# A change to a kernel

A Trainium2 kernel in raw Bass for eight cores. Each change is traced through the code before it is run; then its result is given, and at the end why.

## The inputs

From the reference program:

~~~python
kernel_name = 'mk_adj_preln_d4_adj_r2_cc2d4e'
~~~

The reference program's inputs, by name, type and shape, before any split over the cores:

~~~text
x: float32 [8, 1024, 128]
adj: float32 [8, 1024, 1024]
L0_gnn_eps: float32 [1]
L0_gnn_W1: float32 [128, 256]
L0_gnn_b1: float32 [256]
L0_gnn_W2: float32 [256, 128]
L0_gnn_b2: float32 [128]
L1_gnn_W: float32 [128, 128]
L1_gnn_b: float32 [128]
L2_gnn_W_q: float32 [128, 128]
L2_gnn_W_k: float32 [128, 128]
L2_gnn_W_v: float32 [128, 128]
L2_gnn_W_e: float32 [8, 1]
L2_gnn_W_o: float32 [128, 128]
L3_gnn_W: float32 [4, 128, 128]
L3_gnn_w1: float32 [4, 128]
L3_gnn_b1: float32 [4]
L3_gnn_w2: float32 [4, 128]
L3_gnn_b2: float32 [4]
L3_gnn_alpha: float32 [4]
L3_gnn_bias: float32 [4, 128]
~~~

## The kernel

This version passes the check below. Parts that the changes do not touch are left out, as marked.

~~~python
from contextlib import ExitStack
import numpy as np
import concourse.bass as bass
from concourse import mybir
F32 = mybir.dt.float32
BF16 = mybir.dt.bfloat16
I32 = mybir.dt.int32
ALU = mybir.AluOpType
ACT = mybir.ActivationFunctionType
AX = mybir.AxisListType
P = 128
MASKED = -1.0e30
PENALTY = 1.0e9
LN_EPS = 1e-5
TINY = 1e-20
LEAK = 0.2
def graph_layers(nc, x_in, adj_rows, adj_cols, early_in, late_in, w3_rows_in, out, scratch, shifts, rho_row, sizes):
    _, T, D = x_in.shape
    N = T * P
    C1, H, H3 = sizes["hidden"] // P, sizes["heads"], sizes["gat_heads"]
    HD = D // H
    HALF = 512
    NH = N // HALF
    PARTS = 3
    KS = 6 * HD
    RING = 8
    SCALE = float(HD) ** -0.5
    HT = T // 2
    LN_ACT = T - 2
    WARM = (10, 14, 20, 14, 4, 18, 3)
    assert D == P and NH == 2 and H == 8 and T == 8 and H3 == 4
    uses, count = {}, [0] * 4
    def use(unit, *key):
        uses[key] = (unit, count[unit])
        count[unit] += 1
    use(0, "agg", 0)
    use(1, "hid", 0)
    use(0, "hid", 1)
    use(1, "mlp", 0)
    use(0, "mlp", 1)
    use(2, "amax")
    use(1, "agg", 1)
    use(0, "lin1", 0)
    use(1, "lin1", 1)
    use(2, "hT", 2)
    use(3, "q")
    use(0, "k")
    use(1, "v")
    DIRECT = 2
    MAX_ORDER = [0, 2, 3, 4, 1, 5, 6, 7]
    for h in range(H):
        for i, t in enumerate(MAX_ORDER):
            use((h * T + i + 2) % 4, "max", h, t)
        if h == 5:
            use(2, "maxT", 0)
    use(3, "maxT", 1)
    FOLDS = 6
    fold_order = []
    for h in range(H):
        fold_order += [(h - 1, 1), (h - 1, 2), (h, 0), (h - 1, 3), (h - 1, 4), (h - 1, 5)] if h else [(h, 0)]
    fold_order += [(H - 1, step) for step in range(1, FOLDS)]
    use(2, "pv", 0)
    use(3, "pv", 1)
    BLOCKS = [(j, g) for j in range(T) for g in range(2)]
    HG = H // 2
    for j, g in BLOCKS:
        for h in range(HG * g, HG * g + HG):
            use(h % 2, "score", j, h)
    for k in range(NH):
        use(k, "oN", k)
    for k in range(NH):
        use(2 + k, "oT", k)
    for k in range(NH):
        use(k, "wo", k)
    use(2, "hT", 3)
    use(3, "f12")
    use(2, "f2t")
    use(2, "f2b")
    use(2, "ca")
    for t in range(T):
        use((t + 1) % 2, "fts", t)
    use(3, "rho")
    for c in range(T // 2):
        use(3, "base", c)
    for h in range(H3):
        use(h % 2, "acc", h)
    VW = P + 1
    ACC_W = VW + 1
    ACC_PARTS = [(0, 1, 2), (3, 4, 5), (6, 7)]
    with ExitStack() as ctx:
        def sb(name, shape, dt=F32):
            return ctx.enter_context(nc.sbuf_tensor(name, shape, dt))
        def sem(name):
            return ctx.enter_context(nc.semaphore(name))
        U = [ctx.enter_context(nc.psum_tensor(f"U{i}", [P, N], F32)) for i in range(4)]
        fields = {}
        def pack(tensor, widths):
            at = 0
            for name, width in widths.items():
                fields[name] = tensor[:, at:at + width]
                at += width
            assert at == tensor.shape[1]
# ... lines 103 to 124 left out
        mask0 = sb("mask0", [P, N], BF16)
        kh = [adjB[:, h, N:2 * N] for h in range(H)]
        maskN = [mask0[:, :]] + [adjB[:, t - 1, 0:N] for t in range(1, T)]
        val, expo, elu_total = adjN[:, 4, :], adjN[:, 5, :], adjN[:, 6, :]
# ... lines 129 to 133 left out
        stacks = sb("stacks", [P, 2 * H * N], BF16)
        qs = stacks[:, 0:H * N].rearrange("p (h n) -> p h n", h=H)
        ks = stacks[:, H * N:].rearrange("p (h n) -> p h n", h=H)
        s32 = stacks[:, :].bitcast(F32)
        V_END = T * H3 * VW
# ... lines 139 to 146 left out
        misc = sb("misc", [P, 3 * N])
        parts = misc[:, :].bitcast(BF16).rearrange("p (s k n) -> p s k n", s=2, k=PARTS)
        va = sb("va", [P, T, H, 32])
        xin = sb("xin", [P, T, P])
# ... lines 151 to 158 left out
        RD = len(rd)
# ... lines 160 to 178 left out
        setup_pool = sem("setup_pool")
        setup_dve = sem("setup_dve")
        u12_ready = sem("u12_ready")
        w3a_ready = sem("w3a_ready")
        rows_in = [sem(f"rows_in{i}") for i in range(T)]
        cols_in = [sem(f"cols_in{i}") for i in range(T)]
        adj_max = sem("adj_max")
        adj_sum = sem("adj_sum")
        plain_sum = sem("plain_sum")
        mask_ready = sem("mask_ready")
        x_based = sem("x_based")
        x_stored = sem("x_stored")
        out_ready = sem("out_ready")
        full = [sem(f"full{i}") for i in range(4)]
        free = [sem(f"free{i}") for i in range(4)]
        own_dve = sem("own_dve")
        passed = sem("passed")
        mneg_ready = sem("mneg_ready")
        ln_var = sem("ln_var")
        ln_rstd = sem("ln_rstd")
        ln_coef = sem("ln_coef")
        h_ready = sem("h_ready")
        h_rest = sem("h_rest")
        deg_ok = sem("deg_ok")
        deg_power = sem("deg_power")
        parts_own = sem("parts_own")
        parts_ready = sem("parts_ready")
        parts_out = sem("parts_out")
        k_head = sem("k_head")
        stacked = sem("stacked")
        folded = sem("folded")
        shift_out = sem("shift_out")
        shift_in = [sem(f"shift_in{c}") for c in range(2)]
        half_out = sem("half_out")
        ones_row = sem("ones_row")
        m0_ready = sem("m0_ready")
        pm_ready = sem("pm_ready")
        pm_used = sem("pm_used")
        weights = sem("weights")
        pv_half = sem("pv_half")
        tile_used = sem("tile_used")
        f2_part = sem("f2_part")
        rho_small = sem("rho_small")
        rho_clipped = sem("rho_clipped")
        rho_out = sem("rho_out")
        rho_in = [sem(f"rho_in{h}") for h in range(H3)]
        decays = sem("decays")
        d_ready = sem("d_ready")
        k_ready = sem("k_ready")
        hb_ready = sem("hb_ready")
        rd_ready = sem("rd_ready")
        mixed = sem("mixed")
        ones_col = sem("ones_col")
        acc_part = sem("acc_part")
        val_ready = sem("val_ready")
        exp_ready = sem("exp_ready")
        elu_done = sem("elu_done")
        block = ctx.enter_context(nc.Block())
        def wait_full(eng, *key):
            u, n = uses[key]
            eng.wait_ge(full[u], n + 1)
            return U[u]
        def wait_free(*key):
            u, n = uses[key]
            nc.tensor.wait_ge(free[u], n + 1)
            return U[u]
        def wait_read(eng, *key):
            u, n = uses[key]
            eng.wait_ge(free[u], n + 2)
        def wait_fold(eng, h, step):
            eng.wait_ge(folded, fold_order.index((h, step)) + 1)
        def apart(eng):
            eng.sem_inc(passed, 1)
        def wait_normalised(eng, i, t):
            if t < LN_ACT:
                eng.wait_ge(h_ready, i * LN_ACT + t + 1)
            else:
                eng.wait_ge(h_rest, i + 1)
        def freed(ins, *key):
            return ins.then_inc(free[uses[key][0]], 1)
        def filled(ins, *key):
            return ins.then_inc(full[uses[key][0]], 1)
        E0 = T * H
        W0 = T * H + T
        def sums_of(h, part):
            u, at = (U[h % 2], (part[0] // 3) * HALF) if part[0] < 6 else (U[2], (h % 2) * HALF)
            return u[:, at:at + len(part) * ACC_W].rearrange("p (t c) -> p t c", c=ACC_W)[:, :, P]
        def acc_of(h, t):
            if t < 6:
                at = (t // 3) * HALF + (t % 3) * ACC_W
                return U[h % 2][:, at:at + VW]
            at = (h % 2) * HALF + (t - 6) * ACC_W
            return U[2][:, at:at + VW]
        @block.sync
        def _(sp):
            for k in range(2):
                c = slice(k * HT, (k + 1) * HT)
                sp.dma_start(xin[:, c, :], x_in[:, c, :]).then_inc(x_loaded[k], 16)
            sp.dma_start(early[:, :], early_in).then_inc(early_loaded, 16)
            for t in range(T):
                sp.dma_start(adjT[:, t, :], adj_cols[t]).then_inc(cols_in[t], 16)
            for t in range(T):
                sp.dma_start(adjN[:, t, :], adj_rows[t]).then_inc(rows_in[t], 16)
            sp.dma_start(late[:, :], late_in).then_inc(late_loaded, 16)
            sp.dma_start(ring[:, 2, :], w3_rows_in).then_inc(w3v_loaded, 16)
            for s in range(2):
                sp.wait_ge(parts_ready, s + 1)
                sp.dma_start(scratch[s].rearrange("k r n -> r k n"), parts[:, s, :, :]).then_inc(parts_out, 16)
            sp.wait_ge(parts_out, 32)
            for s, dst in ((0, qs), (1, ks)):
                src = scratch[s].rearrange("k (h d) n -> k d h n", h=H)
                order = (0, 0, 0, 1, 1, 2) if s == 0 else (0, 1, 2, 0, 1, 0)
                for i, k in enumerate(order):
                    sp.dma_start(dst[i * HD:(i + 1) * HD, :, :], src[k]).then_inc(stacked, 16)
            for c in range(2):
                wait_read(sp, "maxT", c)
                sp.dma_start(shifts[c * 4 * N:(c + 1) * 4 * N].rearrange("(k p) -> k p", p=P), mrow[:, c, :]).then_inc(shift_out, 16)
                sp.wait_ge(shift_out, 16 * c + 16)
                sp.dma_start(qs[KS:KS + 1, 4 * c:4 * c + 4, :].rearrange("a h n -> a (h n)"),
                             shifts[c * 4 * N:(c + 1) * 4 * N].unsqueeze(0)).then_inc(shift_in[c], 16)
            wait_read(sp, "rho")
            sp.dma_start(rho_row.rearrange("(k p) -> k p", p=P), rho_rows).then_inc(rho_out, 16)
            sp.wait_ge(rho_out, 16)
            for h in range(H3):
                sp.dma_start(rho[h], rho_row[h * N:(h + 1) * N].unsqueeze(0).to_broadcast([P, N])).then_inc(rho_in[h], 16)
            for k, part in enumerate(ACC_PARTS):
                c = slice(part[0], part[-1] + 1)
                sp.wait_ge(out_ready, k + 1)
                sp.dma_start(out[:, c, :], elu_total.rearrange("p (t d) -> p t d", t=T)[:, c, :]).then_inc(x_stored, 16)
            sp.wait_ge(x_stored, len(ACC_PARTS) * 16)
        @block.gpsimd
        def _(pool):
            nc.gpsimd.memset(ident[:, :], 0.0).then_inc(setup_pool, 1)
            nc.gpsimd.memset(one, 1.0).then_inc(setup_pool, 1)
            nc.gpsimd.memset(mhalf, -0.5).then_inc(setup_pool, 1)
            nc.gpsimd.memset(minus_one, -1.0).then_inc(setup_pool, 1)
            pool.wait_ge(setup_pool, 4)
            nc.gpsimd.affine_select(out=ident[:, :], in_=ident[:, :], compare_op=ALU.not_equal, fill=1.0,
                                    base=0, pattern=[[-1, P]], channel_multiplier=1).then_inc(setup_pool, 1)
            pool.wait_ge(setup_pool, 5)
            def norm(k, between=None):
                for half in range(2):
                    c = slice(half * HT, half * HT + HT)
                    pool.wait_ge(ln_var, 2 * k + half + 1)
                    nc.gpsimd.tensor_tensor(rstd[:, c], ve[:, c], mhalf[:, c], ALU.pow).then_inc(ln_rstd, 1)
                    if half == 0 and between:
                        between()
            def degree_power(k):
                c = slice(k * HT, (k + 1) * HT)
                pool.wait_ge(deg_ok, k + 1)
                nc.gpsimd.tensor_tensor(dpos[:, c], degc[:, c], mhalf[:, c], ALU.pow).then_inc(deg_power, 1)
            norm(0)
            pool.wait_ge(ln_rstd, 2)
            nc.gpsimd.memset(ks[KS:KS + 1, :, :], 1.0).then_inc(ones_row, 1)
            pool.wait_ge(ones_row, 1)
            wait_normalised(pool, 0, LN_ACT - 1)
# ... lines 335 to 338 left out
            norm(2)
            for s, (name, src) in enumerate((("q", tmpT), ("k", m0))):
                wait_read(pool, name)
                nc.gpsimd.tensor_tensor(src[:, :], src[:, :], parts[:, s, 0, :], ALU.subtract).then_inc(parts_own, 1)
                pool.wait_ge(parts_own, 2 * s + 1)
                apart(pool)
                nc.gpsimd.tensor_copy(parts[:, s, 1, :], src[:, :]).then_inc(parts_own, 1)
                pool.wait_ge(parts_own, 2 * s + 2)
                nc.gpsimd.tensor_tensor(parts[:, s, 2, :], src[:, :], parts[:, s, 1, :], ALU.subtract).then_inc(parts_ready, 1)
            for j in range(T):
                if j:
                    pool.wait_ge(pm_ready, j)
                else:
                    pool.wait_ge(parts_ready, 2)
                apart(pool)
# ... lines 354 to 373 left out
        def _(act):
            def normalise(k, src):
                for t in range(LN_ACT):
                    if t % HT == 0:
                        act.wait_ge(ln_coef, 2 * k + t // HT + 1)
                    nc.scalar.activation(hN[:, t, :], src[:, t, :], ACT.Relu, bias=nm[:, t:t + 1],
                                         scale=rstd[:, t:t + 1]).then_inc(h_ready, 1)
            def to_sbuf(dst, *key):
                u = wait_full(act, *key)
                freed(nc.scalar.activation(dst, u[:, :], ACT.Copy), *key)
            def to_sbuf_halves(dst, *key):
                u = wait_full(act, *key)
                nc.scalar.activation(dst[:, 0:HALF], u[:, 0:HALF], ACT.Copy).then_inc(half_out, 1)
                freed(nc.scalar.activation(dst[:, HALF:N], u[:, HALF:N], ACT.Copy), *key)
            def row_sum(t):
                act.wait_ge(rows_in[t], 16)
                nc.scalar.activation(dump, adjN[:, t, :], ACT.Copy, accum_out=asum[:, t:t + 1]).then_inc(plain_sum, 1)
                act.wait_ge(plain_sum, t + 1)
            def exp_sum(t):
                act.wait_ge(adj_max, t + 1)
                nc.scalar.activation(dump, adjN[:, t, :], ACT.Exp, bias=namax[:, t:t + 1],
                                     accum_out=esum[:, t:t + 1]).then_inc(adj_sum, 1)
                act.wait_ge(adj_sum, t + 1)
            def shift_row(c):
                u = wait_full(act, "maxT", c)
                freed(nc.scalar.activation(mrow[:, c, :], u[0:4 * T, 0:P], ACT.Copy), "maxT", c)
            normalise(0, xin)
            for t in range(3):
                row_sum(t)
            to_sbuf_halves(tmpT, "agg", 0)
            row_sum(3)
            act.wait_ge(early_loaded, 16)
            for c in range(C1):
                u = wait_full(act, "hid", c)
                freed(nc.scalar.activation(hid[:, c, :], u[:, :], ACT.Relu, bias=b1c[:, c:c + 1]), "hid", c)
            for t in range(HT, T):
                row_sum(t)
            to_sbuf(amT[:, :], "amax")
            normalise(1, x)
            for t in range(T):
                exp_sum(t)
            to_sbuf_halves(tmpT, "agg", 1)
            nc.scalar.activation(va[:, :, :, HD:32], one.unsqueeze(1).unsqueeze(1).to_broadcast([P, T, H, 32 - HD]), ACT.Copy)
            normalise(2, x)
            to_sbuf_halves(hT, "hT", 2)
            u = wait_full(act, "q")
            nc.scalar.activation(parts[:, 0, 0, :], u[:, :], ACT.Copy, scale=SCALE)
            freed(nc.scalar.activation(tmpT[:, :], u[:, :], ACT.Copy, scale=SCALE), "q")
            u = wait_full(act, "v")
            freed(nc.scalar.activation(va[:, :, :, 0:HD], u[:, :].rearrange("p (t h d) -> p t h d", t=T, h=H), ACT.Copy), "v")
            for h in range(H):
                if h >= 2:
                    wait_fold(act, h - 2, FOLDS - 1)
                for t in MAX_ORDER:
                    if t >= DIRECT:
                        to_sbuf(folds[:, h % 2, t - DIRECT, :], "max", h, t)
                if h == 5:
                    shift_row(0)
            shift_row(1)
            for b, (j, g) in enumerate(BLOCKS):
                for h4 in range(HG):
                    n = b * HG + h4
                    wait_read(act, "score", j, HG * g + h4)
                    nc.scalar.activation(ring[:, n % RING, :], ring[:, n % RING, :], ACT.Exp).then_inc(weights, 1)
            for k in range(NH):
                u = wait_full(act, "pv", 1)
                c = slice(k * HALF, (k + 1) * HALF)
                ins = nc.scalar.activation(hT[:, c], u[:, c], ACT.Copy)
                if k == 0:
                    ins.then_inc(pv_half, 1)
                else:
                    freed(ins, "pv", 1)
            def exp_adj(j):
                act.wait_ge(d_ready, j + 1)
                act.wait_ge(tile_used, E0 + j - RING + 1)
                nc.scalar.activation(ring[:, j, :], adjT[:, j, :], ACT.Exp).then_inc(weights, 1)
            def penalty(j):
                act.wait_ge(weights, E0 + j + 1)
                nc.scalar.activation(adjT[:, j, :], adjT[:, j, :], ACT.Exp, scale=PENALTY).then_inc(k_ready, 1)
            exp_adj(0)
            for k in range(NH):
                u = wait_full(act, "oT", k)
                freed(nc.scalar.activation(hT[:, k * HALF:(k + 1) * HALF], u[:, 0:HALF], ACT.Copy), "oT", k)
            for j in range(1, 4):
                exp_adj(j)
            normalise(3, x)
            to_sbuf_halves(hT, "hT", 3)
            for j in range(4, T):
                exp_adj(j)
            nc.scalar.activation(vals[:, :, :, P], one.unsqueeze(1).to_broadcast([P, T, H3]), ACT.Copy).then_inc(ones_col, 1)
            wait_read(act, "f2b")
            nc.scalar.activation(td[:, :, :], f2m[:, :, :], ACT.Exp)
            nc.scalar.activation(dj[:, :, :], f2m[:, :, :], ACT.Exp, scale=LEAK).then_inc(decays, 1)
            nc.scalar.activation(rhoN[:, :, :].rearrange("p h t -> p t h"), f1x[:, :, :], ACT.Exp, scale=-(1.0 - LEAK)).then_inc(rho_small, 1)
            penalty(0)
            u = wait_full(act, "rho")
            freed(nc.scalar.activation(rho_rows, u[0:H3 * T, 0:P], ACT.Copy), "rho")
            for j in range(1, T):
                penalty(j)
            def scaled_rho(h, j):
                n = h * T + j
                if n >= RD:
                    act.wait_ge(mixed, n - RD + 1)
                else:
                    act.wait_ge(decays, 1)
                if j == 0:
                    act.wait_ge(rho_in[h], 16)
                nc.scalar.activation(rd[n % RD], rho[h], ACT.Copy, scale=dj[:, j, h:h + 1]).then_inc(rd_ready, 1)
            def elu_exp(h):
                act.wait_ge(val_ready, h + 1)
                if h:
                    act.wait_ge(elu_done, h)
                nc.scalar.activation(expo, val, ACT.Exp, bias=minus_one).then_inc(exp_ready, 1)
            for h in range(H3):
                for j in range(T):
# ... lines 489 to 491 left out
                    if h == 0 and j == 3:
                        act.wait_ge(tile_used, W0)
                        freed(nc.scalar.activation(caT[:, :], U[2][:, :], ACT.Copy), "ca")
            h = H3 - 1
            elu_exp(h - 1)
            act.wait_ge(elu_done, h)
            for k, part in enumerate(ACC_PARTS):
                c = slice(part[0] * P, (part[-1] + 1) * P)
                act.wait_ge(val_ready, h + 1 + k)
                nc.scalar.activation(expo[:, c], val[:, c], ACT.Exp, bias=minus_one).then_inc(exp_ready, 1)
        @block.tensor
        def _(pe):
            for i in range(4):
                pe.sem_inc(free[i], 1)
            pe.wait_ge(setup_pool, 5)
            def half(ap, i):
                return ap[:, i * HALF:(i + 1) * HALF]
            def halves(u, lhsT, rhs, second=None):
                for i in range(NH):
                    if i and second:
                        second()
                    last = pe.matmul(half(u, i), lhsT, half(rhs, i), start=True, stop=True)
                return last
            def made(*key):
                wait_read(pe, *key)
            def half_made(i):
                pe.wait_ge(half_out, i + 1)
            def aggregate(i, diag):
                u = wait_free("agg", i)
                for m in range(T):
                    if i == 0:
                        pe.wait_ge(cols_in[m], 16)
                    wait_normalised(pe, i, m)
                    for k in range(NH):
                        pe.matmul(half(u, k), hN[:, m, :], half(adjT[:, m, :], k), start=(m == 0), stop=False, skip_group_check=True)
                    last = pe.matmul(u[:, m * P:(m + 1) * P], hN[:, m, :], diag, start=False, stop=(m == T - 1), skip_group_check=True)
                filled(last, "agg", i)
            def features_up(k, *key):
                u = wait_free(*key)
                for t in range(T):
                    if t == HT:
                        keep_clock(WARM[4])
                    wait_normalised(pe, k, t)
                    last = pe.transpose(u[:, t * P:(t + 1) * P], hN[:, t, :], ident[:, :])
                filled(last, *key)
            def keep_clock(count):
                for _ in range(count):
                    pe.matmul(U[3][:, 0:P], ident[:, :], ident[:, :], start=True, stop=True)
            keep_clock(WARM[0])
            pe.wait_ge(setup_dve, 1)
# ... lines 542 to 544 left out
            for c in range(C1):
                u = wait_free("hid", c)
                filled(halves(u, w1[:, c * P:(c + 1) * P], tmpT, None if c else lambda: made("agg", 0)), "hid", c)
            for k in range(2):
                for c in range(C1):
# ... lines 550 to 552 left out
                    for t in range(HT):
                        n = k * HT + t
                        last = pe.matmul(u[:, t * P:(t + 1) * P], hid[:, c, n * P:(n + 1) * P], w2[:, c, :],
                                         start=(c == 0 and t == 0), stop=(c == C1 - 1), skip_group_check=True)
                filled(last, "mlp", k)
            u = wait_free("amax")
# ... lines 559 to 563 left out
            aggregate(1, ident[:, :])
            pe.wait_ge(late_loaded, 16)
            half_made(1)
            for k in range(2):
                u = wait_free("lin1", k)
                if k:
                    made("agg", 1)
                for t in range(HT):
                    n = k * HT + t
                    last = pe.matmul(u[:, t * P:(t + 1) * P], tmpT[:, n * P:(n + 1) * P], wT[:, 0, :], start=True, stop=True)
                filled(last, "lin1", k)
            keep_clock(WARM[2])
            features_up(2, "hT", 2)
            half_made(2)
            u = wait_free("k")
            filled(halves(u, wT[:, 2, :], hT, lambda: made("hT", 2)), "k")
            u = wait_free("q")
            filled(halves(u, wT[:, 1, :], hT), "q")
            u = wait_free("v")
            for t in range(T):
                last = pe.matmul(u[:, t * P:(t + 1) * P], hT[:, t * P:(t + 1) * P], wT[:, 3, :], start=True, stop=True)
            filled(last, "v")
            def turn_shifts(c):
                u = wait_free("maxT", c)
                pe.wait_ge(mneg_ready, c + 1)
                apart(pe)
                filled(pe.transpose(u[0:4 * T, 0:P], mneg[:, 4 * c:4 * c + 4, :].rearrange("p h t -> p (h t)"), ident[:, :]), "maxT", c)
            made("q")
            for h in range(H):
                pe.wait_ge(k_head, h + 1)
                for t in MAX_ORDER:
                    u = wait_free("max", h, t)
                    for i in range(NH):
                        last = pe.matmul(half(u, i), parts[:, 0, 0, t * P:(t + 1) * P], half(kh[h], i), start=True, stop=t < DIRECT)
                    if t >= DIRECT:
                        if h == 0:
                            pe.wait_ge(mask_ready, t + 1)
                        for i in range(NH):
                            last = pe.matmul(half(u, i), identB[:, :], half(maskN[t], i), start=False, stop=True)
                    filled(last, "max", h, t)
                if h == 5:
                    turn_shifts(0)
            def attend(b, k):
                j, g = BLOCKS[b]
                pv = U[uses["pv", g][0]]
                if k == 0:
                    pe.wait_ge(weights, (b + 1) * HG)
                for h4 in range(HG):
                    last = pe.matmul(pv[32 * h4:32 * h4 + 32, k * HALF:(k + 1) * HALF], va[:, j, HG * g + h4, :],
                                     half(ring[:, (b * HG + h4) % RING, :], k),
                                     start=(j == 0), stop=(j == T - 1), tile_position=(0, 32 * h4), skip_group_check=True)
                if k == 1:
                    last.then_inc(tile_used, HG)
            pe.wait_ge(stacked, 192)
            pe.wait_ge(ones_row, 1)
            made("v")
            wait_free("pv", 0)
            for b, (j, g) in enumerate(BLOCKS):
                if j == 0:
                    pe.wait_ge(shift_in[g], 16)
                for h4 in range(HG):
                    h = HG * g + h4
                    u = wait_free("score", j, h)
                    filled(halves(u, ks[0:KS + 1, h, j * P:(j + 1) * P], qs[0:KS + 1, h, :]), "score", j, h)
                    if (b, h4) == (0, 1):
                        wait_free("maxT", 1)
                        keep_clock(WARM[5])
                        turn_shifts(1)
                    if (b, h4) == (0, 2):
                        wait_free("pv", 1)
                    if (b, h4) in ((0, 2), (0, 3), (1, 0), (1, 1)):
                        keep_clock(WARM[6])
                    if b and h4 >= 2:
                        attend(b - 1, h4 - 2)
            pe.wait_ge(tile_used, T * H - HG)
            pe.sem_inc(full[uses["pv", 0][0]], 1)
            attend(len(BLOCKS) - 1, 0)
            attend(len(BLOCKS) - 1, 1)
            pe.wait_ge(tile_used, T * H)
            pe.sem_inc(full[uses["pv", 1][0]], 1)
            for k in range(NH):
                u = wait_free("oN", k)
                for g, src in ((0, tmpT), (1, hT)):
                    if k == 0 and g == 1:
                        pe.wait_ge(pv_half, 1)
                    else:
                        made("pv", g)
                    for t in range(HT):
                        n = k * HT + t
                        last = pe.transpose(u[:, g * HALF + t * P:g * HALF + (t + 1) * P], src[:, n * P:(n + 1) * P], ident[:, :])
                filled(last, "oN", k)
            for k in range(NH):
# ... lines 656 to 660 left out
            for k in range(NH):
                u = wait_free("wo", k)
                made("oT", k)
                for t in range(HT):
                    n = k * HT + t
                    last = pe.matmul(u[:, t * P:(t + 1) * P], hT[:, n * P:(n + 1) * P], wT[:, 4, :], start=True, stop=True)
                filled(last, "wo", k)
            keep_clock(WARM[3])
            features_up(3, "hT", 3)
            half_made(3)
            def softmax_adj(j):
                u = wait_free("ca") if j == 0 else U[uses[("ca",)][0]]
                pe.wait_ge(weights, E0 + j + 1)
                for k in range(NH):
                    last = pe.matmul(half(u, k), hN[:, j, :], half(ring[:, j, :], k), start=(j == 0), stop=(j == T - 1),
                                     skip_group_check=True)
                last.then_inc(tile_used, 1)
            def features(t):
                u = wait_free("fts", t)
                filled(pe.matmul(u[:, 0:H3 * P], hT[:, t * P:(t + 1) * P], fields["w3"], start=True, stop=True), "fts", t)
            u = wait_free("f12")
            pe.wait_ge(u12_ready, 1)
            for t in range(T):
                if t == HT:
                    made("hT", 3)
                last = pe.matmul(u[:, t * 2 * H3:(t + 1) * 2 * H3], hT[:, t * P:(t + 1) * P], u12[:, :, :].rearrange("p k h -> p (k h)"),
                                 start=True, stop=True)
            filled(last, "f12")
            features(0)
# ... lines 690 to 693 left out
            u = wait_free("f2b")
            filled(pe.matmul(u[:, 0:H3], f2top.to_broadcast([H3, P]), ident[0:H3, 0:H3], start=True, stop=True), "f2b")
            for t in range(2, 4):
                softmax_adj(t - 2)
# ... lines 698 to 706 left out
            def base(c):
                u = wait_free("base", c)
                made("ca")
                pe.wait_ge(w3a_ready, 1)
                for i in range(2):
                    t = 2 * c + i
                    last = pe.matmul(half(u, i), caT[:, t * P:(t + 1) * P], w3a, start=True, stop=True)
                filled(last, "base", c)
            def weigh(h, j, t):
                return pe.matmul(acc_of(h, t), ring[:, j, t * P:(t + 1) * P], vals[:, j, h, :],
                                 start=(j == 0 and t in (0, 3, 6)), stop=(j == T - 1), skip_group_check=True)
            LAST_J = 5
            pe.wait_ge(ones_col, 1)
            for h in range(H3):
                wait_free("acc", h)
                for j in range(LAST_J if h == H3 - 1 else T):
                    pe.wait_ge(mixed, h * T + j + 1)
                    for t in range(T):
                        if j == 0 and t == 6:
                            if h < 2:
                                made("ca")
                            else:
                                pe.wait_ge(val_ready, h - 1)
                        last = weigh(h, j, t)
# ... lines 731 to 740 left out
        def _(dve):
            V = nc.vector
            steps = [0]
            def own(ins):
                steps[0] += 1
                ins.then_inc(own_dve, 1)
                dve.wait_ge(own_dve, steps[0])
            def own_freed(ins, *key):
                freed(ins, *key)
                wait_read(dve, *key)
            def layer_norm(i, src, ready=None, with_degree=False):
                def coefficients(k):
                    c = slice(k * HT, k * HT + HT)
                    dve.wait_ge(ln_rstd, 2 * i + k + 1)
                    if with_degree:
                        dve.wait_ge(deg_power, k + 1)
                        own(V.tensor_tensor(dinv[:, c], deg[:, c], dpos[:, c], ALU.mult))
                        own(V.tensor_tensor(rstd[:, c], rstd[:, c], dinv[:, c], ALU.mult))
                    V.scalar_tensor_tensor(nm[:, c], mv[:, c, 0], -1.0, rstd[:, c], ALU.mult, ALU.mult).then_inc(ln_coef, 1)
                for k in range(2):
                    if ready:
                        ready(k)
                    if k:
                        coefficients(k - 1)
                    for t in range(k * HT, k * HT + HT):
                        last = V.bn_stats(st[:, t, :], src[:, t, :])
                    own(last)
                    apart(dve)
                    for t in range(k * HT, k * HT + HT):
                        last = V.bn_aggr(mv[:, t, :], st[:, t, :])
                    own(last)
                    c = slice(k * HT, k * HT + HT)
                    V.tensor_scalar(ve[:, c], mv[:, c, 1], LN_EPS, None, ALU.add).then_inc(ln_var, 1)
                coefficients(1)
                dve.wait_ge(ln_coef, 2 * i + 2)
                for t in range(LN_ACT, T):
                    ins = V.tensor_scalar(hN[:, t, :], src[:, t, :], rstd[:, t:t + 1], nm[:, t:t + 1], ALU.mult, ALU.add)
                own(ins)
                V.tensor_scalar(hN[:, LN_ACT:T, :], hN[:, LN_ACT:T, :], 0.0, None, ALU.max).then_inc(h_rest, 1)
            def half_nodes(u):
                return u[:, 0:HALF].rearrange("p (t d) -> p t d", t=HT)
            def set_diagonal(k):
                dve.wait_ge(x_loaded[k], 16)
                if k:
                    dve.wait_ge(early_loaded, 16)
                    dve.wait_ge(setup_pool, 5)
                    own(V.tensor_scalar(oneE, epsc, 1.0, None, ALU.add))
                    V.tensor_scalar(identE[:, :], ident[:, :], oneE, None, ALU.mult).then_inc(setup_dve, 1)
# ... lines 789 to 791 left out
            def degrees(k):
                c = slice(k * HT, (k + 1) * HT)
                dve.wait_ge(plain_sum, (k + 1) * HT)
                own(V.tensor_scalar(deg[:, c], asum[:, c], 1.0, None, ALU.add))
                V.tensor_scalar(degc[:, c], deg[:, c], 1e-30, None, ALU.max).then_inc(deg_ok, 1)
                own(V.tensor_scalar(deg[:, c], deg[:, c], 0.0, None, ALU.is_gt))
# ... lines 798 to 803 left out
            def add_mlp(k):
                u = wait_full(dve, "mlp", k)
                c = slice(k * HT, (k + 1) * HT)
                own_freed(V.tensor_tensor(x[:, c, :], xin[:, c, :], half_nodes(u), ALU.add), "mlp", k)
                if k:
                    degrees(1)
            dve.wait_ge(x_based, 1)
            layer_norm(1, x, ready=add_mlp, with_degree=True)
            dve.wait_ge(late_loaded, 16)
            dve.wait_ge(w3v_loaded, 16)
            own(V.tensor_scalar(wneg, wec, -1.0, None, ALU.mult))
            own(V.tensor_tensor(wabs, wec, wneg, ALU.max))
            own(V.tensor_scalar(wabs, wabs, TINY, None, ALU.max))
            own(V.tensor_scalar(wpos, wec, 0.0, None, ALU.max))
            own(V.tensor_scalar(signf[:, :], wec, 0.0, float(N), ALU.is_lt, ALU.mult))
            own(V.tensor_copy(signi[:, :], signf[:, :]))
            own(V.tensor_scalar(oma, alc, -1.0, 1.0, ALU.mult, ALU.add))
            for i in range(2):
                own(V.tensor_tensor(utmp[:, :, :], w3, w3v[:, i, :, :], ALU.mult))
                own(V.tensor_reduce(u12[:, i, :], utmp[:, :, :], AX.X, ALU.add))
            own(V.tensor_scalar(fields["b3"], fields["b3"], 1.0, None, ALU.add))
            dve.sem_inc(u12_ready, 1)
            sign = [dve.value_load(signi[0:1, h:h + 1], min_val=0, max_val=N) for h in range(H // 2)]
            for t in range(T):
                dve.wait_ge(adj_sum, max(t, 1))
                if t:
                    dve.wait_ge(mask_ready, t)
                V.tensor_scalar(maskN[t], adjN[:, t, :], 0.0, MASKED, ALU.is_equal, ALU.mult).then_inc(mask_ready, 1)
            dve.wait_ge(adj_sum, T)
            V.reciprocal(re, esum)
            def add_lin1(k):
                c = slice(k * HT, (k + 1) * HT)
                u = wait_full(dve, "lin1", k)
                for t in range(HT):
                    n = k * HT + t
                    ins = V.scalar_tensor_tensor(hN[:, n, :], u[:, t * P:(t + 1) * P], dinv[:, n:n + 1], bgr, ALU.mult, ALU.add)
                own_freed(ins, "lin1", k)
                own(V.scalar_tensor_tensor(x[:, c, :], hN[:, c, :], 0.0, x[:, c, :], ALU.max, ALU.add))
            layer_norm(2, x, ready=add_lin1)
            sign += [dve.value_load(signi[0:1, h:h + 1], min_val=0, max_val=N) for h in range(H // 2, H)]
            u = wait_full(dve, "k")
            own(V.tensor_copy(parts[:, 1, 0, :], u[:, :]))
            def head_keys(*heads):
                for h in heads:
                    V.tensor_scalar(kh[h], parts[:, 1, 0, :], headm[:, h:h + 1], None, ALU.mult).then_inc(k_head, 1)
            head_keys(0)
            freed(V.tensor_copy(m0[:, :], u[:, :]), "k")
            head_keys(1)
            def fold(h, step):
                width = HALF >> max(step - 1, 0)
                if step < 2:
                    wait_read(dve, "max", h, DIRECT + 3 * step + 2)
                    f = folds[:, h % 2, 3 * step:3 * step + 3, :]
                else:
                    wait_fold(dve, h, step - 1)
                    f = folds[:, h % 2, 0:T - DIRECT, :]
                if step == FOLDS - 1:
                    ins = V.tensor_reduce(mx[:, h, DIRECT:T], f[:, :, 0:2 * width], AX.X, ALU.max)
                else:
                    ins = V.tensor_tensor(f[:, :, 0:width], f[:, :, 0:width], f[:, :, width:2 * width], ALU.max)
                ins.then_inc(folded, 1)
            def direct_max(h, t):
                u = wait_full(dve, "max", h, t)
                apart(dve)
                freed(V.tensor_tensor_reduce(u[:, :], u[:, :], maskN[t], 1.0, 3.0 * MASKED, ALU.add, ALU.max,
                                             mx[:, h, t:t + 1]), "max", h, t)
            def shifts_of(c):
                wait_fold(dve, 4 * c + 3, FOLDS - 1)
                wait_read(dve, "max", 4 * c + 3, DIRECT - 1)
                g = slice(4 * c, 4 * c + 4)
                own(V.tensor_tensor(mneg[:, g, :], wpos[:, g].unsqueeze(2).to_broadcast([P, 4, T]),
                                    amax.unsqueeze(1).to_broadcast([P, 4, T]), ALU.mult))
                own(V.tensor_tensor(mneg[:, g, :], mneg[:, g, :], mx[:, g, :], ALU.add))
                V.tensor_scalar(mneg[:, g, :], mneg[:, g, :], -1.0, None, ALU.mult).then_inc(mneg_ready, 1)
            for h in range(H):
                direct_max(h, 0)
                if h:
                    fold(h - 1, 1)
                    fold(h - 1, 2)
                else:
                    head_keys(2, 3)
                direct_max(h, 1)
                fold(h, 0)
                if h == 0:
                    head_keys(4, 5)
                if h == 1:
                    head_keys(6, 7)
                if h:
                    fold(h - 1, 3)
                    fold(h - 1, 4)
                    fold(h - 1, 5)
                if h == 4:
                    shifts_of(0)
            for step in range(1, FOLDS):
                fold(H - 1, step)
            shifts_of(1)
            def pm_done(j):
                wait_read(dve, "score", j, H - 2)
                wait_read(dve, "score", j, H - 1)
                dve.sem_inc(pm_used, 1)
            for b, (j, g) in enumerate(BLOCKS):
                dve.wait_ge(pm_ready, j + 1)
                for h in range(HG * g, HG * g + HG):
                    n = b * HG + h % HG
                    u = wait_full(dve, "score", j, h)
                    if n >= RING:
                        dve.wait_ge(tile_used, n - RING + 1)
                    ins = V.scalar_tensor_tensor(ring[:, n % RING, :], pm[:, bass.ds(sign[h] + (j % 2) * 2 * N, N)],
                                                 wabs[:, h:h + 1], u[:, :], ALU.mult, ALU.add)
                    freed(ins, "score", j, h)
                    if b and h % HG == 1 and BLOCKS[b - 1][1]:
                        pm_done(BLOCKS[b - 1][0])
            pm_done(T - 1)
            u = wait_full(dve, "pv", 0)
            freed(V.tensor_copy(tmpT[:, :], u[:, :]), "pv", 0)
            V.tensor_tensor(w3a.rearrange("p (h n) -> p h n", h=H3), w3, oma.unsqueeze(2).to_broadcast([P, H3, P]), ALU.mult).then_inc(w3a_ready, 1)
            for k in range(NH):
                u = wait_full(dve, "oN", k)
                o4 = u[:, :].rearrange("p (g t h d) -> p g t h d", g=2, t=HT, h=4)
                own(V.reciprocal(rden[:, :, :, :], o4[:, :, :, :, HD]))
                for g in range(2):
                    ins = V.tensor_tensor(hN[:, k * HT:(k + 1) * HT, g * 4 * HD:(g + 1) * 4 * HD].rearrange("p t (h d) -> p t h d", h=4),
                                          o4[:, g, :, :, 0:HD], rden[:, g, :, :].unsqueeze(3).to_broadcast([P, HT, 4, HD]), ALU.mult)
                own_freed(ins, "oN", k)
            def add_wo(k):
                u = wait_full(dve, "wo", k)
                c = slice(k * HT, (k + 1) * HT)
                own_freed(V.tensor_tensor(x[:, c, :], x[:, c, :], half_nodes(u), ALU.add), "wo", k)
            layer_norm(3, x, ready=add_wo)
            def features(t):
                u = wait_full(dve, "fts", t)
                freed(V.tensor_copy(vals[:, t, :, 0:P], u[:, 0:H3 * P].rearrange("p (h d) -> p h d", h=H3)), "fts", t)
# ... lines 936 to 954 left out
            def base(c):
                u = wait_full(dve, "base", c)
                dve.wait_ge(hb_ready, 2 * c + 2)
                for i in range(2):
                    t = 2 * c + i
                    ins = V.scalar_tensor_tensor(hb[:, t, :], u[:, i * HALF:(i + 1) * HALF], re[:, t:t + 1], hb[:, t, :], ALU.mult, ALU.add)
                freed(ins, "base", c)
            x_of = x[:, :, :].rearrange("p t d -> p (t d)")
            def normalise_part(h, part):
                t0, n = part[0], len(part)
                own(V.reciprocal(r1[:, h, t0:t0 + n], sums_of(h, part)))
                own(V.tensor_scalar(r1[:, h, t0:t0 + n], r1[:, h, t0:t0 + n], alc[:, h:h + 1], None, ALU.mult))
                for t in part:
                    ins = V.scalar_tensor_tensor(val[:, t * P:(t + 1) * P], acc_of(h, t)[:, 0:P], r1[:, h, t:t + 1],
                                                 hb[:, t, h * P:(h + 1) * P], ALU.mult, ALU.add)
                return ins
            def elu(h):
                dve.wait_ge(exp_ready, h + 1)
                own(V.scalar_tensor_tensor(expo, expo, 1.0, val, ALU.min, ALU.max))
                V.scalar_tensor_tensor(x_of, expo, 1.0 / H3, x_of, ALU.mult, ALU.add).then_inc(elu_done, 1)
# ... lines 975 to 994 left out
            dve.wait_ge(elu_done, h)
            for k, part in enumerate(ACC_PARTS):
                dve.wait_ge(acc_part, k + 1)
                normalise_part(h, part).then_inc(val_ready, 1)
# ... lines 999 to 1002 left out
def kernel(**inputs):
# ... lines 1004 to 1010 left out
    def by_rows(w):
        return w.reshape(-1, P, w.shape[-1]).transpose(1, 0, 2).reshape(P, -1)
    def same(v):
        return _np.broadcast_to(v.reshape(1, -1), (P, v.size))
    early = {"w1": a["L0_gnn_W1"], "w2": by_rows(a["L0_gnn_W2"]), "b1": a["L0_gnn_b1"].reshape(-1, P).T,
             "b2": same(a["L0_gnn_b2"]), "eps": same(a["L0_gnn_eps"])}
# ... lines 1017 to 1035 left out
    given = {name: nc.dram_tensor(name, v.shape, _mybir.dt.from_np(v.dtype), kind="ExternalInput").ap() for name, v in per_graph[0].items()}
    out = nc.dram_tensor("out_x", (P, tiles, width), _mybir.dt.float32, kind="ExternalOutput").ap()
    scratch = nc.dram_tensor("scratch_qk_parts", (2, 3, width, nodes), _mybir.dt.bfloat16, kind="Internal").ap()
    shifts = nc.dram_tensor("scratch_shifts", (sizes["heads"] * nodes,), _mybir.dt.bfloat16, kind="Internal").ap()
    rho_row = nc.dram_tensor("scratch_rho", (sizes["gat_heads"] * nodes,), _mybir.dt.float32, kind="Internal").ap()
    graph_layers(nc, given["x_tiles"], given["adj_rows"], given["adj_cols"], given["early"], given["late"], given["w3_rows"],
                 out, scratch, shifts, rho_row, sizes)
    r = _run(nc, per_graph, core_ids=list(range(graphs)))
    return _np.stack([r.results[g]["out_x"].transpose(1, 0, 2).reshape(nodes, width) for g in range(graphs)])
~~~

## The check

Each version is built for the chip and then run in the instruction-level simulator with its race detector on. The run must end, and the outputs must be finite and agree with the reference within bounds. A version can fail by a data race, a semaphore race, a deadlock, NaN or inf, wrong values, a read of memory that it has not written, or a refusal by the build. The simulator fills memory that was never written with NaN and refuses most reads of bytes that still belong to an earlier tile.

## Change 1, to the kernel above

~~~diff
--- before.py
+++ after.py
@@ -55,6 +55,7 @@
             use(2, "maxT", 0)
     use(3, "maxT", 1)
     FOLDS = 6
+    KEYED = 3
     fold_order = []
     for h in range(H):
         fold_order += [(h - 1, 1), (h - 1, 2), (h, 0), (h - 1, 3), (h - 1, 4), (h - 1, 5)] if h else [(h, 0)]
@@ -205,6 +206,10 @@
         parts_ready = sem("parts_ready")
         parts_out = sem("parts_out")
         k_head = sem("k_head")
+        high_q = sem("high_q")
+        high_k = sem("high_k")
+        high_out = sem("high_out")
+        high_stacked = sem("high_stacked")
         stacked = sem("stacked")
         folded = sem("folded")
         shift_out = sem("shift_out")
@@ -281,15 +286,24 @@
                 sp.dma_start(adjN[:, t, :], adj_rows[t]).then_inc(rows_in[t], 16)
             sp.dma_start(late[:, :], late_in).then_inc(late_loaded, 16)
             sp.dma_start(ring[:, 2, :], w3_rows_in).then_inc(w3v_loaded, 16)
+            Q_ORDER, K_ORDER = (0, 0, 0, 1, 1, 2), (0, 1, 2, 0, 1, 0)
+            def stack(s, i):
+                src = scratch[s].rearrange("k (h d) n -> k d h n", h=H)
+                return sp.dma_start((qs, ks)[s][i * HD:(i + 1) * HD, :, :], src[(Q_ORDER, K_ORDER)[s][i]])
+            sp.wait_ge(high_k, 1)
+            sp.wait_ge(high_q, 1)
+            for s in (1, 0):
+                sp.dma_start(scratch[s, 0], parts[:, s, 0, :]).then_inc(high_out, 16)
+            sp.wait_ge(high_out, 32)
+            for s in (1, 0):
+                stack(s, 0).then_inc(high_stacked, 16)
             for s in range(2):
                 sp.wait_ge(parts_ready, s + 1)
-                sp.dma_start(scratch[s].rearrange("k r n -> r k n"), parts[:, s, :, :]).then_inc(parts_out, 16)
+                sp.dma_start(scratch[s, 1:PARTS].rearrange("k r n -> r k n"), parts[:, s, 1:PARTS, :]).then_inc(parts_out, 16)
             sp.wait_ge(parts_out, 32)
-            for s, dst in ((0, qs), (1, ks)):
-                src = scratch[s].rearrange("k (h d) n -> k d h n", h=H)
-                order = (0, 0, 0, 1, 1, 2) if s == 0 else (0, 1, 2, 0, 1, 0)
-                for i, k in enumerate(order):
-                    sp.dma_start(dst[i * HD:(i + 1) * HD, :, :], src[k]).then_inc(stacked, 16)
+            for s in range(2):
+                for i in range(1, 6):
+                    stack(s, i).then_inc(stacked, 16)
             for c in range(2):
                 wait_read(sp, "maxT", c)
                 sp.dma_start(shifts[c * 4 * N:(c + 1) * 4 * N].rearrange("(k p) -> k p", p=P), mrow[:, c, :]).then_inc(shift_out, 16)
@@ -417,7 +431,7 @@
             normalise(2, x)
             to_sbuf_halves(hT, "hT", 2)
             u = wait_full(act, "q")
-            nc.scalar.activation(parts[:, 0, 0, :], u[:, :], ACT.Copy, scale=SCALE)
+            nc.scalar.activation(parts[:, 0, 0, :], u[:, :], ACT.Copy, scale=SCALE).then_inc(high_q, 1)
             freed(nc.scalar.activation(tmpT[:, :], u[:, :], ACT.Copy, scale=SCALE), "q")
             u = wait_full(act, "v")
             freed(nc.scalar.activation(va[:, :, :, 0:HD], u[:, :].rearrange("p (t h d) -> p t h d", t=T, h=H), ACT.Copy), "v")
@@ -590,11 +604,16 @@
                 filled(pe.transpose(u[0:4 * T, 0:P], mneg[:, 4 * c:4 * c + 4, :].rearrange("p h t -> p (h t)"), ident[:, :]), "maxT", c)
             made("q")
             for h in range(H):
-                pe.wait_ge(k_head, h + 1)
+                if h < KEYED:
+                    pe.wait_ge(k_head, h + 1)
+                    queries, keys = parts[:, 0, 0, :], kh[h]
+                else:
+                    pe.wait_ge(high_stacked, 32)
+                    queries, keys = qs[0:HD, h, :], ks[0:HD, h, :]
                 for t in MAX_ORDER:
                     u = wait_free("max", h, t)
                     for i in range(NH):
-                        last = pe.matmul(half(u, i), parts[:, 0, 0, t * P:(t + 1) * P], half(kh[h], i), start=True, stop=t < DIRECT)
+                        last = pe.matmul(half(u, i), queries[:, t * P:(t + 1) * P], half(keys, i), start=True, stop=t < DIRECT)
                     if t >= DIRECT:
                         if h == 0:
                             pe.wait_ge(mask_ready, t + 1)
@@ -614,7 +633,7 @@
                                      start=(j == 0), stop=(j == T - 1), tile_position=(0, 32 * h4), skip_group_check=True)
                 if k == 1:
                     last.then_inc(tile_used, HG)
-            pe.wait_ge(stacked, 192)
+            pe.wait_ge(stacked, 160)
             pe.wait_ge(ones_row, 1)
             made("v")
             wait_free("pv", 0)
@@ -842,7 +861,8 @@
             layer_norm(2, x, ready=add_lin1)
             sign += [dve.value_load(signi[0:1, h:h + 1], min_val=0, max_val=N) for h in range(H // 2, H)]
             u = wait_full(dve, "k")
-            own(V.tensor_copy(parts[:, 1, 0, :], u[:, :]))
+            V.tensor_copy(parts[:, 1, 0, :], u[:, :]).then_inc(high_k, 1)
+            dve.wait_ge(high_k, 1)
             def head_keys(*heads):
                 for h in heads:
                     V.tensor_scalar(kh[h], parts[:, 1, 0, :], headm[:, h:h + 1], None, ALU.mult).then_inc(k_head, 1)
@@ -881,13 +901,9 @@
                     fold(h - 1, 1)
                     fold(h - 1, 2)
                 else:
-                    head_keys(2, 3)
+                    head_keys(2)
                 direct_max(h, 1)
                 fold(h, 0)
-                if h == 0:
-                    head_keys(4, 5)
-                if h == 1:
-                    head_keys(6, 7)
                 if h:
                     fold(h - 1, 3)
                     fold(h - 1, 4)
~~~

### Trace

1. Hunks in order.
 - `KEYED = 3`: a constant.
 - Four new semaphores: `high_q`, `high_k`, `high_out`, `high_stacked`.
 - SP queue: part 0 of q and k goes to `scratch[s, 0]` early. Rows 0..15 of `ks` and `qs` are filled from it. Parts 1..2 go out after `parts_ready`, then ten more stack transfers run instead of twelve.
 - ACT: the write of `parts[:, 0, 0, :]` now increments `high_q`.
 - PE max loop: heads 0..2 use `kh[h]`; heads 3..7 use `qs[0:HD, h, :]` and `ks[0:HD, h, :]`.
 - PE: the `stacked` wait drops from 192 to 160.
 - DVE: the `own` around the k copy becomes `then_inc(high_k, 1)` plus a wait.
 - DVE: `head_keys(2)` only; keys 3..7 are no longer made.

2. Is the DVE counter still right? `own` raised `steps[0]` and `own_dve` together, so removing one call removes both. The copy now increments `high_k` to 1, and `dve.wait_ge(high_k, 1)` stands before `head_keys(0)` reads `parts[:, 1, 0, :]`. That read-after-write still has its semaphore. SP also waits for 1; only one instruction increments it.

3. Do the early stores read finished data? `parts[:, 0, 0, :]` is written by the ACT copy that carries `high_q`, and `parts[:, 1, 0, :]` by the DVE copy that carries `high_k`. SP waits for both, then issues two stores. Of the later instructions on these two slices, Pool's subtract, `head_keys` and PE max for h < 3 only read. Pool writes `parts[:, s, 1, :]` and `parts[:, s, 2, :]`, which are other bytes.

4. Can `high_out` pass early? Two DMAs add 16 each, in flight together, and SP waits for 32, their total. The Trainium skill says that only the full increment means the data has landed, and that a dependent DMA must wait on that semaphore; the wait does so. Then `stack(1, 0)` and `stack(0, 0)` read `scratch[1]` and `scratch[0]` at k = 0 only. The two stack transfers raise `high_stacked` to 32, again waited for in total.

5. Shapes: D = 128, H = 8, HD = 16, KS = 96. `scratch[s, 0]` is [128, 1024] and `parts[:, s, 0, :]` the same. `scratch[s, 1:PARTS].rearrange("k r n -> r k n")` is [128, 2, 1024], as is `parts[:, s, 1:PARTS, :]`. Stack i writes rows 16i..16i+15 from [16, 8, 1024]; i = 0 gives 0..15, i = 3 gives 48..63, i = 5 gives 80..95. All rows 0..95 are covered once, in the unchanged orders. Both orders begin with part 0, which is the early data.

6. Later stack transfers: those with part 0 (q at i = 1, 2; k at i = 3, 5) read `scratch[s, 0]`, ordered by the earlier `high_out` wait on the same SP queue. Those with parts 1 or 2 follow `parts_out` 32. Two loops of five give 10 × 16 = 160, which is the new PE constant. Score matmuls also read rows 0..15; PE has already waited for `high_stacked` 32 at h = 3. Row 96 comes from `ones_row` and `shift_in`, unchanged.

7. Is the max value unchanged? Old: queries over 128 rows against `kh[h]`, zero outside head h by `headm`. New for h = 3: `qs[d, 3, n]` is row 48+d of the same bf16 q part, against the matching k rows. The nonzero products are the same 16. With t = 0, lhsT is [16, 128] and rhs [16, 512]; both start at partition 0 in bf16. The result is the same up to rounding.

8. Does the K = 16 matmul upset the PSUM group? `start=True` writes 128 partitions of one bank, so the clear covers all four quadrants. The following identB matmul, K = 128 with `start=False`, adds over the same 128 × 512. A collision between different row tiles of one tiling mode is the hazard to ask about. The two K = 16 matmuls sit on the same row tile in different banks, and the identB matmul uses the whole array. The Trainium skill says matmuls start and complete in program order. It does not describe a change from a small row group to the full array within one bank; the f2b matmul already has K = 4 and M = 128, which shows the operand form is accepted.

9. Removed keys: PE waits `k_head` for 1, 2, 3 and DVE makes heads 0, 1, 2, the third after `direct_max(0, 0)`. No printed line reads `kh[3]`..`kh[7]`. `maskN` lies in the lower halves of the `adjN` tiles, apart from `kh`. Between `fold(h, 0)` and `fold(h - 1, 3)` the folds keep their own waits, and `fold_order` still matches: for h = 1 it is (0,1), (0,2), (1,0), (0,3).

10. Deadlock? PE at h = 3 needs `high_stacked`, which needs SP, which needs `high_k` and `high_q`. Those need the "k" and "q" fills, issued by PE before the max loop. DVE reaches the k copy before any max work, and ACT reaches q before its folds. SP's earlier DMAs have no waits. The chain does not return to the max loop.

11. What held the bytes of `stacks` rows 0..15 before? The old first write came after `parts_ready` 2; the new one after `high_k` and `high_q`. ACT's earlier work (`dump`, `hid`) precedes `high_q` in its queue, DVE's precedes `high_k`, and PE's work before the "k" fill precedes it. In the gap, live are, among others, `tmpT`, `m0`, `parts`, `va`, `wT`. `m0` and `tmpT` are declared in left-out lines, so an overlap with `stacks` cannot be excluded from print; `m0[:, :]` and `tmpT[:, :]` are indexed like tensors of their own. `folds` was already live beside the old stack transfers.

12. Reuse afterwards: `s32` views are written after the scores, which PE issues after all max matmuls. The early reads of `misc` by DMA finish before SP passes `high_out`, and that precedes `stacked` 160.

13. Weighing: the riskiest new access is PE's read of `qs[0:HD, h, :]` and `ks[0:HD, h, :]` at h = 3, closed by `pe.wait_ge(high_stacked, 32)` behind `sp.wait_ge(high_out, 32)`. What remains open is the unseen placement of `m0` and `tmpT`, which would give a race if shared. No printed line shows a fault, so the forecast is a pass.

Verdict before the run: it passes the check (chance of passing: 83 in 100).

### Result

The version passed the check. It also gave the right result on a Trainium2 chip.

## Why change 1 passed

A near version failed with a semaphore race:

~~~text
SemaphoreRace: Activation (I-335) increments semaphore 154:high_ready from 1 to 2 and is not ordered after DVE (I-2404)'s wait for it >= 1, which can be met by DVE (I-2402) (incremented it to 1) and also by this update: on hardware the wait may pass after either.
~~~

From that version to this one:

~~~diff
--- before.py
+++ after.py
@@ -207,5 +207,6 @@
         parts_out = sem("parts_out")
         k_head = sem("k_head")
-        high_ready = sem("high_ready")
+        high_q = sem("high_q")
+        high_k = sem("high_k")
         high_out = sem("high_out")
         high_stacked = sem("high_stacked")
@@ -290,5 +291,6 @@
                 src = scratch[s].rearrange("k (h d) n -> k d h n", h=H)
                 return sp.dma_start((qs, ks)[s][i * HD:(i + 1) * HD, :, :], src[(Q_ORDER, K_ORDER)[s][i]])
-            sp.wait_ge(high_ready, 2)
+            sp.wait_ge(high_k, 1)
+            sp.wait_ge(high_q, 1)
             for s in (1, 0):
                 sp.dma_start(scratch[s, 0], parts[:, s, 0, :]).then_inc(high_out, 16)
@@ -430,5 +432,5 @@
             to_sbuf_halves(hT, "hT", 2)
             u = wait_full(act, "q")
-            nc.scalar.activation(parts[:, 0, 0, :], u[:, :], ACT.Copy, scale=SCALE).then_inc(high_ready, 1)
+            nc.scalar.activation(parts[:, 0, 0, :], u[:, :], ACT.Copy, scale=SCALE).then_inc(high_q, 1)
             freed(nc.scalar.activation(tmpT[:, :], u[:, :], ACT.Copy, scale=SCALE), "q")
             u = wait_full(act, "v")
@@ -860,6 +862,6 @@
             sign += [dve.value_load(signi[0:1, h:h + 1], min_val=0, max_val=N) for h in range(H // 2, H)]
             u = wait_full(dve, "k")
-            V.tensor_copy(parts[:, 1, 0, :], u[:, :]).then_inc(high_ready, 1)
-            dve.wait_ge(high_ready, 1)
+            V.tensor_copy(parts[:, 1, 0, :], u[:, :]).then_inc(high_k, 1)
+            dve.wait_ge(high_k, 1)
             def head_keys(*heads):
                 for h in heads:
~~~

The early path has SP send out part 0 of q and k as soon as two engines have written it, so the easiest place to break is how their readiness is signalled. ACT writes `parts[:, 0, 0, :]` and DVE writes `parts[:, 1, 0, :]`; nothing printed orders the one copy against the other. DVE must also wait for its own copy before `head_keys(0)` reads it. Here each copy has a counter with one producer: `.then_inc(high_q, 1)` and `.then_inc(high_k, 1)`. So `dve.wait_ge(high_k, 1)` can be met only by the DVE copy, and SP takes both with `sp.wait_ge(high_k, 1)` and `sp.wait_ge(high_q, 1)`.

In the near version both copies raised `high_ready`. SP's wait for 2 needed both and was sound, but DVE waited for `high_ready` >= 1. The message names DVE I-2402 as the update to 1, Activation I-335 as the unordered update to 2, and DVE I-2404 as the wait either can meet. I-2402 and I-335 are the k and q copies, the only two instructions in the lines shown that raise `high_ready`. Had ACT been first, `head_keys(0)` could have read `parts[:, 1, 0, :]` before the copy landed. The rule comes from the message; the Trainium skill's VectorE page adds that the DRAIN does not make a same-engine read-after-write safe. The early wait before the change was on `own_dve`, raised by DVE's own instructions.

The trace in hindsight. The forecast was right. Steps 2 and 3 decided it: one incrementing instruction for `high_k`, and SP waiting on each writer separately. Recounted: two stores give 32, two early stacks 32, ten later stacks 160.

Step 9 is right on the keys and on the fold order, though its list for h = 1 stops before (0,4) and (0,5), which follow in `fold_order`. Its "`maskN` lies in the lower halves of the `adjN` tiles" is false for t = 0: `maskN` begins with `mask0[:, :]`, a tensor of its own, which is also apart from `kh`.

Step 8 left open the change from a 16-row group to the whole array within one bank. The run on the chip gave the right result. Steps 11 and 13 rested on left-out declarations of `m0` and `tmpT`; the pass shows no conflict reported there.

To carry over. When two engines each signal a piece of data that becomes ready early, check every wait below the total: a shared semaphore may serve the reader that waits for both, yet let a wait for 1 pass on the other engine's increment.
